# Ring gathers split into four separately signalled parts, a pacing semaphore from TensorE to GpSimd, and denser row-by-row fetches on the sync and scalar queues

A Trainium2 kernel in Tile, reviewed for correctness before it was run.

## The reference

~~~python
import numpy as np
import jax
import jax.numpy as jnp
def _softmax(x, axis=-1):
    return jax.nn.softmax(x, axis=axis)
def _gelu(x):
    return jax.nn.gelu(x, approximate=True)
def _silu(x):
    return jax.nn.silu(x)
def _sigmoid(x):
    return jax.nn.sigmoid(x)
def _layernorm(x, axis=-1, eps=1e-05):
    m = jnp.mean(x, axis=axis, keepdims=True)
    v = jnp.var(x, axis=axis, keepdims=True)
    return (x - m) / jnp.sqrt(v + eps)
def _scatter_add(tgt, idx, src, axis=0):
    return tgt.at[idx].add(src)
def _segment_sum(src, seg, n):
    return jax.ops.segment_sum(src, seg, n)
kernel_name = 'mk_gnn_preln_d1_gnn_r8_3d1fe4'
def setup_inputs(seed: int=0):
    np.random.seed(seed)
    _w = jnp.asarray
    def _rec_inputs():
        import jax
        import jax.numpy as jnp
        _gk = jax.random.key(seed)
        x = -0.0002117 + 1 * jax.random.normal(jax.random.fold_in(_gk, 1), (12500, 256), jnp.float32)
        src = jax.random.randint(jax.random.fold_in(_gk, 2), (200000,), 0, 12500, jnp.int32)
        dst = jax.random.randint(jax.random.fold_in(_gk, 3), (200000,), 0, 12500, jnp.int32)
        _o = jnp.argsort(dst, stable=True)
        src = src[_o]
        dst = dst[_o]
        return (x, src, dst)
    x, src, dst = _rec_inputs()
    def _L0_gnn_setup():
        import jax, jax.numpy as jnp
        import numpy as np
        N = 12500
        D = 256
        E = 37500
        BN_EPS = 1e-05
        def _batchnorm(x, gamma, beta):
            mean = jnp.mean(x, axis=0)
            var = jnp.var(x, axis=0)
            return (x - mean) * jax.lax.rsqrt(var + BN_EPS) * gamma + beta
        key = jax.random.key(seed)
        ks = jax.random.split(key, 8)
        h = jax.random.normal(ks[0], (N, D), dtype=jnp.float32)
        edge_index = jax.random.randint(ks[1], (2, E), 0, N, dtype=jnp.int64)
        W1 = jax.random.normal(ks[2], (D, 2 * D), dtype=jnp.float32) / np.sqrt(D)
        b1 = jnp.zeros((2 * D,), dtype=jnp.float32)
        g1 = jnp.ones((2 * D,), dtype=jnp.float32)
        bt1 = jnp.zeros((2 * D,), dtype=jnp.float32)
        W2 = jax.random.normal(ks[3], (2 * D, D), dtype=jnp.float32) / np.sqrt(2 * D)
        b2 = jnp.zeros((D,), dtype=jnp.float32)
        g2 = jnp.ones((D,), dtype=jnp.float32)
        bt2 = jnp.zeros((D,), dtype=jnp.float32)
        eps_gin = jnp.zeros((), dtype=jnp.float32)
        return {'h': h, 'edge_index': edge_index, 'W1': W1, 'b1': b1, 'g1': g1, 'bt1': bt1, 'W2': W2, 'b2': b2, 'g2': g2, 'bt2': bt2, 'eps_gin': eps_gin}
    _L0_gnn_all = _L0_gnn_setup()
    _L0_gnn_in = {k: v for k, v in _L0_gnn_all.items() if k in ('W1', 'b1', 'g1', 'bt1', 'W2', 'b2', 'g2', 'bt2', 'eps_gin')}
    del _L0_gnn_all
    return {'x': x, 'src': src, 'dst': dst, 'L0_gnn_W1': _L0_gnn_in['W1'], 'L0_gnn_b1': _L0_gnn_in['b1'], 'L0_gnn_g1': _L0_gnn_in['g1'], 'L0_gnn_bt1': _L0_gnn_in['bt1'], 'L0_gnn_W2': _L0_gnn_in['W2'], 'L0_gnn_b2': _L0_gnn_in['b2'], 'L0_gnn_g2': _L0_gnn_in['g2'], 'L0_gnn_bt2': _L0_gnn_in['bt2'], 'L0_gnn_eps_gin': _L0_gnn_in['eps_gin']}
def reference(x, src, dst, L0_gnn_W1, L0_gnn_b1, L0_gnn_g1, L0_gnn_bt1, L0_gnn_W2, L0_gnn_b2, L0_gnn_g2, L0_gnn_bt2, L0_gnn_eps_gin):
    import jax
    import jax.numpy as jnp
    def _L0_gnn_ref(h, edge_index, W1, b1, g1, bt1, W2, b2, g2, bt2, eps_gin):
        import jax, jax.numpy as jnp
        import numpy as np
        N = 12500
        D = 256
        E = 37500
        BN_EPS = 1e-05
        def _batchnorm(x, gamma, beta):
            mean = jnp.mean(x, axis=0)
            var = jnp.var(x, axis=0)
            return (x - mean) * jax.lax.rsqrt(var + BN_EPS) * gamma + beta
        src, dst = (edge_index[0], edge_index[1])
        agg = jax.ops.segment_sum(h[src], dst, num_segments=N)
        z = (1.0 + eps_gin) * h + agg
        t = jnp.dot(z, W1) + b1
        t = jax.nn.relu(_batchnorm(t, g1, bt1))
        conv_out = jnp.dot(t, W2) + b2
        out = jax.nn.relu(_batchnorm(conv_out + h, g2, bt2))
        return out
    edge_index = jnp.stack([src, dst])
    h = jnp.maximum(_layernorm(x, axis=-1), 0.0)
    x = x + _L0_gnn_ref(h, edge_index, L0_gnn_W1, L0_gnn_b1, L0_gnn_g1, L0_gnn_bt1, L0_gnn_W2, L0_gnn_b2, L0_gnn_g2, L0_gnn_bt2, L0_gnn_eps_gin)
    return x
_drawn_inputs = setup_inputs
def setup_inputs(seed=0):
    import zlib
    import numpy as np
    out = dict(_drawn_inputs(seed))
    spreads = {'L0_gnn_b1': (0.0, 0.8),
     'L0_gnn_g1': (1.0, 0.2),
     'L0_gnn_bt1': (0.0, 0.302),
     'L0_gnn_b2': (0.0, 0.8),
     'L0_gnn_g2': (1.0, 0.2),
     'L0_gnn_bt2': (0.0, 0.1)}
    factors = {}
    for name, (base, spread) in spreads.items():
        noise = np.random.default_rng([zlib.crc32(name.encode()), seed]).standard_normal(out[name].shape)
        drawn = base * np.exp(spread * noise) if base else spread * noise
        out[name] = jnp.asarray(drawn.astype(out[name].dtype))
    for name, factor in factors.items():
        out[name] = (out[name] * factor).astype(out[name].dtype)
    return out
~~~

## The kernel before

This version passed the check below.

Parts that the change does not touch are left out, as marked.

~~~python
import functools
from contextlib import ExitStack
import concourse.bass as bass
import concourse.tile as tile
from concourse import mybir
from concourse._compat import with_exitstack
F32 = mybir.dt.float32
F32R = mybir.dt.float32r
U8 = mybir.dt.uint8
I32 = mybir.dt.int32
AF = mybir.ActivationFunctionType
OP = mybir.AluOpType
PSUM = bass.MemoryType.PSUM
DRAM = bass.MemoryType.DRAM
P = 128
R = 4
EPS = 1e-5
GT = 12
MARGIN = 64
AHEAD = 4
LEAD = 30
EARLY = 2
FRONT = 2
RING = 4
LOW = 8
XIN = 1
PIECE = 32
SOONER = 7
SINGLES = (("sync", 33, 9), ("scalar", 37, 9))
COPIES = 2
GROUP = 4
GAHEAD = 3
CLOSE = 5
@with_exitstack
def kernel_body(
    ctx: ExitStack,
    tc: tile.TileContext,
    x: bass.AP,
    src: bass.AP,
    dst: bass.AP,
    w1: bass.AP,
    b1: bass.AP,
    g1: bass.AP,
    bt1: bass.AP,
    w2: bass.AP,
    b2: bass.AP,
    g2: bass.AP,
    bt2: bass.AP,
    eps_gin: bass.AP,
    out: bass.AP,
):
    nc = tc.nc
    N, D = x.shape
    E = src.shape[0]
    H = w1.shape[1]
    DC = D // P
    HC = H // P
    CH = P * R
    NCH = -(-N // CH)
    assert N % R == 0 and E // P >= LEAD * GT
    chunks = []
    for g in range(NCH):
        rows = min(CH, N - g * CH)
        chunks.append((g * CH, rows // R))
    NTILE = -(-E // P)
    full_tiles = E // P
    left = E - full_tiles * P
    NG = -(-NTILE // GT)
    assert max(LEAD, NCH) < NG - CLOSE
    STEP = -(-N * P * GT // E)
    WIDE = P + 2 * MARGIN
    NBLK = -(-max(NTILE, NG * GT) // P)
    PU = -(-max(NTILE, NG * GT) // NBLK)
    consts = ctx.enter_context(tc.tile_pool(name="consts", bufs=1))
    dram = ctx.enter_context(tc.tile_pool(name="dram", bufs=1, space=DRAM))
    h_one = dram.tile([N, D], F32, name="h_one")
    def move(eng, sb, table, g, store):
        n0, w = chunks[g]
        full = w - w % 16
        for p0, p1 in ((0, full), (full, w)):
# ... lines 81 to 83 left out
            if store:
                eng.dma_start(side, sb[p0:p1])
            else:
                eng.dma_start(sb[p0:p1], side)
    jp = consts.tile([P, P], I32, name="jp")
    nc.gpsimd.iota(jp, pattern=[[1, P]], base=0, channel_multiplier=-1)
    ident = consts.tile([P, P], F32, name="ident")
    diagonal = nc.vector.tensor_scalar(ident, jp, 0.0, None, op0=OP.is_equal)
    ones = consts.tile([P, 1], F32, name="ones")
    nc.vector.memset(ones, 1.0)
    epst = consts.tile([P, 1], F32, name="epst")
    nc.vector.memset(epst, EPS)
    srcT = consts.tile([P, NBLK * P], I32, name="srcT")
    dstT = consts.tile([P, NBLK * P], F32, name="dstT")
    shift = consts.tile([P, NG], F32, name="shift")
    base = consts.tile([P, NG], F32, name="base")
    flag = consts.tile([1, 1], I32, name="flag")
    col_i = consts.tile([P, WIDE], I32, name="col_i")
    row_i = consts.tile([P, 1], I32, name="row_i")
    srcE = consts.tile([P, EARLY * GT], I32, name="srcE")
    srcF = consts.tile([P, 1], I32, name="srcF")
    lands = [
        (consts.tile([P, LOW, D], F32, name=f"gta{k}"), consts.tile([P, GT - LOW, D], F32, name=f"gtb{k}"))
        for k in range(EARLY)
    ]
    early = [((0, LOW, a), (LOW, GT, b)) for a, b in lands]
    def slots(ga, t, n=1):
        for lo, hi, tile_ in ga:
            if lo <= t < hi:
                assert t + n <= hi
                return tile_[:, t - lo : t - lo + n, :]
    def slot(ga, t):
        return slots(ga, t)[:, 0, :]
    def relative(to, start):
        nc.vector.tensor_tensor(
# ... lines 119 to 123 left out
    gin = consts.tile([P, 1], F32, name="gin")
    gin1 = consts.tile([P, 1], F32, name="gin1")
    w1s = consts.tile([P, DC, H], F32, name="w1s")
    w2s = consts.tile([P, HC, D], F32, name="w2s")
    vec_list = [(b1, HC), (g1, HC), (bt1, HC), (b2, DC), (g2, DC), (bt2, DC)]
    VN = sum(n for _, n in vec_list)
    vrows = consts.tile([VN, P], F32, name="vrows")
    vcols = consts.tile([P, VN], F32, name="vcols")
# ... lines 132 to 137 left out
    with ExitStack() as es:
        raw = es.enter_context(tc.tile_pool(name="raw", bufs=1))
        ps_t = es.enter_context(tc.tile_pool(name="ps_t", bufs=3, space=PSUM))
        ps_v = es.enter_context(tc.tile_pool(name="ps_v", bufs=1, space=PSUM))
        PART = NBLK * P
# ... lines 143 to 146 left out
        ahead = raw.tile([EARLY * GT, P], I32, name="ahead")
        nc.sync.dma_start(ahead, src[: EARLY * GT * P].rearrange("(p e) -> p e", e=P))
        aheadf = raw.tile([EARLY * GT, P], F32, name="aheadf")
        with tc.issue_after(diagonal.ins):
            nc.vector.tensor_copy(aheadf, ahead)
        pe = ps_v.tile([P, EARLY * GT], F32, name="pe")
# ... lines 153 to 163 left out
        pv = ps_v.tile([P, VN], F32, name="pv")
        with tc.issue_after(turned.ins):
            nc.tensor.transpose(pv, vrows, ident[:VN, :VN])
        with tc.issue_after(placed.ins):
            nc.vector.tensor_scalar(gin1, gin, 1.0, None, op0=OP.add)
            raws = {}
            for name, arr in (("d", dst), ("s", src)):
                raws[name] = ti = raw.tile([P, PART], I32, name="rawi_" + name)
# ... lines 172 to 180 left out
            for name, to in (("d", dstT), ("s", srcT)):
                tf = raw.tile([P, PART], F32, name="rawf_" + name)
                columns = to[:, : PU * NBLK].rearrange("p (q b) -> p b q", b=NBLK)
                for b0 in range(0, NBLK, 4):
# ... lines 185 to 189 left out
                    pt = ps_t.tile([P, 4, P], F32, name="pt")
# ... lines 191 to 196 left out
        first = raw.tile([P, P], F32, name="first")
        nc.gpsimd.memset(first, 0.0)
        nc.gpsimd.memset(first[0:1, :], 1.0)
        pb = ps_v.tile([P, NG], F32, name="pb")
# ... lines 201 to 204 left out
        place = raw.tile([P, NG], I32, name="place")
# ... lines 206 to 217 left out
        rel = raw.tile([P, NG * GT], F32, name="rel")
        relative(rel, pb)
        below = raw.tile([P, NG * GT], F32, name="below")
        top = raw.tile([P, 3], F32, name="top")
        cnt = raw.tile([P, 6], F32, name="cnt")
        nc.vector.memset(cnt, 0.0)
        ends = raw.tile([P, 2], F32, name="ends")
        for k, end in enumerate((P, 2 * MARGIN + 1)):
            nc.vector.memset(ends[:, k : k + 1], float(1 - end))
        zero = raw.tile([P, 1], F32, name="zero")
# ... lines 228 to 241 left out
        pc = ps_v.tile([P, 6], F32, name="pc")
        nc.tensor.matmul(pc[:1, :], lhsT=ones, rhs=cnt, start=True, stop=True)
        both = raw.tile([1, 6], F32, name="both")
        nc.vector.tensor_copy(both, pc[:1, :])
        some = raw.tile([1, 1], F32, name="some")
# ... lines 247 to 249 left out
    st1 = consts.tile([P, HC, NCH, 6], F32, name="st1")
    st2 = consts.tile([P, DC, NCH, 6], F32, name="st2")
    mv1 = consts.tile([P, HC, 2], F32, name="mv1")
    mv2 = consts.tile([P, DC, 2], F32, name="mv2")
# ... lines 254 to 263 left out
    def norm(pool, st, mv, count, gamma, beta, bias, tag, upto=1):
        for f in range(count):
            nc.vector.bn_aggr(mv[:, f, :], st[:, f, upto - 1 :, :].rearrange("p g s -> p (g s)"))
        sc = pool.tile([P, count], F32, name="sc" + tag)
        of = pool.tile([P, count], F32, name="of" + tag)
        sd = pool.tile([P, count], F32, name="sd" + tag)
        mean = pool.tile([P, count], F32, name="mean" + tag)
# ... lines 271 to 287 left out
    def layernorm(ln, xt, w, ht):
        st = ln.tile([P, R, 6], F32, name="st")
        mv = ln.tile([P, R, 2], F32, name="mv")
# ... lines 291 to 293 left out
        sd = ln.tile([P, R], F32, name="sd")
        nc.scalar.activation(sd[:w], mv[:w, :, 1], AF.Sqrt, bias=epst[:w])
        rs = ln.tile([P, R], F32, name="rs")
        nc.vector.reciprocal(rs[:w], sd[:w])
        nb = ln.tile([P, R], F32, name="nb")
# ... lines 299 to 305 left out
    def fast():
# ... lines 307 to 310 left out
        def pieces(g):
            whole = sum(rows == P for _, rows in parts[g])
            yield 0, whole, P
            for c, rows in parts[g][whole:]:
                yield c, c + 1, rows
        def carry(eng, sb, table, g, store):
            n0 = chunks[g][0]
            for c0, c1, rows in pieces(g):
# ... lines 319 to 325 left out
        with ExitStack() as fs:
            keep = fs.enter_context(tc.tile_pool(name="keep", bufs=1))
            norm1 = [keep.tile([P, HC], F32, name=name) for name in ("sc1", "of1", "sd1", "mean1")]
# ... lines 329 to 333 left out
            h_cols = dram.tile([NCH, P, DC, CH], F32, name="h_cols")
            t_tab = dram.tile([NCH, P, HC, CH], F32, name="t_tab")
            h_one = dram.tile([N, D], F32, name="h_one")
            with ExitStack() as es:
                rows_pool = es.enter_context(tc.tile_pool(name="rows", bufs=RING))
                sel = es.enter_context(tc.tile_pool(name="sel", bufs=2))
                lines = es.enter_context(tc.tile_pool(name="lines", bufs=1))
                zcp = es.enter_context(tc.tile_pool(name="zc", bufs=4))
                tsp = es.enter_context(tc.tile_pool(name="ts", bufs=4))
                ps_i = es.enter_context(tc.tile_pool(name="ps_i", bufs=1, space=PSUM))
                ps_s = es.enter_context(tc.tile_pool(name="ps_s", bufs=2, space=PSUM))
                ps_z = es.enter_context(tc.tile_pool(name="ps_z", bufs=2, space=PSUM))
                ps_t = es.enter_context(tc.tile_pool(name="ps_t2", bufs=3, space=PSUM))
                es.enter_context(tc.manual_schedule())
                lead = [rows_pool.tile([P, 2 * GT, D], F32, name="gt") for _ in range(RING)]
# ... lines 349 to 355 left out
                near_pe = ps_i.tile([P, WIDE + NG], F32, name="col")
# ... lines 357 to 359 left out
                row = keep.tile([P, 1], F32, name="row")
                nc.vector.tensor_copy(row, row_i)
                relative(dstT, start)
                nc.vector.tensor_scalar(shift, shift, row, None, op0=OP.add)
                moments, scaled = {}, {}
                def look(v, pairs, tag, k):
                    n = 2 * pairs
                    st = sel.tile([P, n, 3], F32, name="st" + tag, bufs=3)
                    waited = tag == "g" and wait_for(k, nc.vector)
                    for c in reversed(range(0, n, 2)):
                        two = slots(v, c, 2)
                        reader = nc.vector.bn_stats(
                            st[:, c : c + 2, :].rearrange("p c s -> p (c s)"),
                            two.rearrange("p c d -> p d c"),
                        )
                        if waited:
                            behind(k, reader)
                            waited = False
                    moments[tag, k] = st
                def root(tag, k):
                    st = moments[tag, k]
                    sd = sel.tile([P, st.shape[1]], F32, name="sd" + tag, bufs=3)
                    nc.scalar.activation(sd, st[:, :, 2], AF.Sqrt, bias=epst, scale=1.0 / D)
                    moments[tag, k] = st, sd
                def scale(tag, k):
                    st, sd = moments.pop((tag, k))
                    n = st.shape[1]
                    rs = sel.tile([P, n], F32, name="rs" + tag, bufs=3)
                    nc.vector.reciprocal(rs, sd)
                    nb = sel.tile([P, n], F32, name="nb" + tag, bufs=3)
                    nc.vector.scalar_tensor_tensor(nb, st[:, :, 1], -1.0, rs, op0=OP.mult, op1=OP.mult)
                    scaled[tag, k] = rs, nb
                def relus(v, rows, to, tag, k):
                    rs, nb = scaled.pop((tag, k))
                    for c in reversed(range(rows)):
                        nc.scalar.activation(
                            slot(to, c), slot(v, c), AF.Relu, bias=nb[:, c : c + 1], scale=rs[:, c : c + 1]
                        )
                def relu_of(t, f):
                    part = t[:, f % DC, :]
                    nc.scalar.activation(part, part, AF.Relu, bias=of1[:, f : f + 1], scale=sc1[:, f : f + 1])
                xts, hts, pcs = {}, {}, {}
                def x_chunk(g):
                    if g >= NCH:
                        return
                    n = chunks[g][1] * R
                    xts[g] = x_places[g % 4]
                    if n < CH:
                        nc.vector.memset(xts[g], 0.0)
                    carry(nc.sync, xts[g], x, g, store=False)
                def look_chunk(g):
                    look(((0, R, xts[g]),), -(-len(parts[g]) // 2), "c", g)
                def h_chunk(g):
                    hts[g] = h_places[g % 3]
                    n = len(parts[g])
                    relus(((0, R, xts.pop(g)),), n, ((0, R, hts[g]),), "c", g)
                    x_chunk(g + 3)
                def h_rows(g):
                    carry(nc.sync, hts[g], h_one, g, store=True)
                def turn(g):
                    ht = hts.pop(g)
                    pcs[g] = []
                    for d in range(DC):
                        ph = ps_t.tile([P, CH], F32, name="ph")
                        for c in range(len(parts[g])):
                            nc.tensor.transpose(
                                ph[:, c * P : (c + 1) * P], ht[:, c, d * P : (d + 1) * P], ident
                            )
                        pcs[g].append(ph)
                def turn_out(g):
                    n = chunks[g][1] * R
                    hc = col_places[g % 2]
                    for d, ph in enumerate(pcs.pop(g)):
                        if d % 2:
                            nc.scalar.copy(hc[:, d, :n], ph[:, :n])
                        else:
                            nc.vector.tensor_copy(hc[:, d, :n], ph[:, :n])
                    nc.sync.dma_start(h_cols[g, :, :, :n], hc[:, :, :n])
                groups = [(t0, min(GT, NTILE - t0)) for t0 in range(0, NTILE, GT)]
                gathered = {i: early[i] for i in range(EARLY)}
                landing = [tc.alloc_semaphore(f"whole{k}") for k in range(AHEAD + 1 + RING)]
                inside = tc.alloc_semaphore("inside")
                uses, arrival = [0] * len(landing), {}
                def place_of(i):
                    return i % (AHEAD + 1) if i < LEAD else AHEAD + 1 + i % RING
# ... lines 445 to 447 left out
                alone, due = {}, {}
                for name, i0, every in SINGLES:
                    for k in range(NG):
                        if i0 + int(k * every) < NG - 5:
                            alone.setdefault(i0 + int(k * every), []).append((name, every))
                ROW = D * 4
# ... lines 454 to 456 left out
                for j in range(max(len(names) for names in alone.values())):
                    nodes = lines.tile([lots, P], I32, name=f"starts{j}")
                    e0 = (opening * GT + j) * P
                    nc.sync.dma_start(
                        nodes, bass.AP(tensor=src.tensor, offset=src.offset + e0, ap=[[GT * P, lots], [1, P]])
                    )
                    nc.vector.tensor_scalar(nodes, nodes, float(ROW), None, op0=OP.mult)
                    starts.append(nodes)
                h_bytes = h_one.rearrange("n d -> (n d)").bitcast(U8)
                arrived = [tc.alloc_semaphore(f"arrived{k}") for k in range(len(singles_at))]
                placing = {}
                for i in sorted(alone):
                    for j, (name, every) in enumerate(alone[i]):
                        m = len(placing)
                        placing[i, j] = m % len(singles_at), m // len(singles_at) + 1
                        for q in range(P // PIECE):
                            due.setdefault((name, i - SOONER + int(q * every * PIECE / P)), []).append((i, j, q * PIECE))
                def fetch(name, step):
                    eng = getattr(nc, name)
                    for i, j, q in due.pop((name, step), ()):
                        k, _ = placing[i, j]
                        place, c = singles_at[k]
                        k_line = i - opening
                        _, ats = nc.values_load_multi_w_load_instructions(
                            starts[j][k_line : k_line + 1, q : q + PIECE], engines=[eng.engine],
                            min_val=0, max_val=(N - 1) * ROW, skip_runtime_bounds_check_because="src names nodes",
                        )
                        for r, at in enumerate(ats):
                            single = eng.dma_start(
                                place[q + r : q + r + 1, c, :].bitcast(U8),
                                h_bytes[bass.ds(at, ROW)].rearrange("(o b) -> o b", o=1),
                            )
                            tc.no_tile_sem_insts.add(single.ins.name)
                            tc.add_to_no_dep_group(f"single{i}_{j}", single.ins)
                            single.then_inc(arrived[k], 16)
                def gather(i):
                    t0, n = groups[i]
                    a = len(alone.get(i, ()))
                    k = i % (AHEAD + 1)
                    if i >= LEAD:
                        pair = rows_pool.tile([P, 2 * GT, D], F32, name="gt")
                        ga = [(a, GT, pair[:, a:GT, :])]
                        for j in range(a):
                            place, c = singles_at[placing[i, j][0]]
                            ga.append((j, j + 1, place[:, c : c + 1, :]))
                    elif k < EARLY:
                        ga = early[k]
                    else:
                        ga = ((0, GT, singles[k - EARLY]),)
                    for t in reversed(range(t0 + a, t0 + n)):
                        rows = left if t == full_tiles else P
                        fetch = nc.gpsimd.indirect_dma_start(
                            out=slot(ga, t - t0)[:rows], out_offset=None, in_=x if i < LEAD else h_one,
                            in_offset=bass.IndirectOffsetOnAxis(ap=srcT[:rows, t : t + 1], axis=0),
                        )
                        if i < NG - 2:
                            tc.no_tile_sem_insts.add(fetch.ins.name)
                            tc.add_to_no_dep_group(f"rows{i}", fetch.ins)
                            fetch.then_inc(inside if t > t0 + a else landing[place_of(i)], 16)
                    if i < NG - 2:
                        uses[place_of(i)] += 1
                        arrival[i] = landing[place_of(i)], 16 * uses[place_of(i)]
                    gathered[i] = ga
                def wait_for(i, eng):
                    if i in arrival:
                        eng.wait_ge(*arrival.pop(i))
                        return True
                def behind(i, reader):
                    tc.declare_no_dep(reader.ins, group=f"rows{i}", reason="its engine waits for the group's semaphore")
                    tc.declare_fence(reader.ins, group=f"rows{i}")
                def span(i):
                    return STEP * i - MARGIN, STEP * i - MARGIN + WIDE
                def width(i):
                    return min(WIDE, N - span(i)[0])
                def reach(i):
                    lo, hi = span(i)
                    return range(max(lo, 0) // CH, -(-min(hi, N) // CH))
                zc, ohs, summed, zss, ats, placed, slices = {}, {}, {}, {}, {}, {}, {}
                def z_load(c):
                    n = chunks[c][1] * R
                    zc[c] = zcp.tile([P, DC, CH], F32, name="zc")
                    nc.sync.dma_start(zc[c][:, :, :n], h_cols[c, :, :, :n])
                def z_scale(c):
                    n = chunks[c][1] * R
                    nc.scalar.activation(zc[c][:, :, :n], zc[c][:, :, :n], AF.Copy, scale=gin1)
                def edges(i):
                    t0, n = groups[i]
                    ohs[i] = sel.tile([P, GT, P], F32, name="oh", bufs=FRONT + 2)
                    oh = ohs[i][:, :n, :]
                    nc.vector.tensor_tensor(
                        oh,
                        col[:, :P].unsqueeze(1).to_broadcast([P, n, P]),
                        dstT[:, t0 : t0 + n].unsqueeze(2).to_broadcast([P, n, P]),
                        op=OP.is_equal,
                    )
                halves = []
                def sum_place(i):
                    if not halves:
                        pair = ps_s.tile([P, 2, D], F32, name="ps")
                        halves.extend((pair[:, 1, :], pair[:, 0, :]))
                    return halves.pop()
                def sums(i, among=()):
                    t0, n = groups[i]
                    ga, oh = gathered.pop(i), ohs.pop(i)
                    waited = wait_for(i, nc.tensor)
                    ps = sum_place(i)
                    a = sum((i, j) in placing for j in range(n))
                    order = list(reversed(range(a + 1, n))) + list(reversed(range(a))) + [a]
                    at = {(k + 1) * n // (len(among) + 1): work for k, work in enumerate(among)}
                    for k, j in enumerate(order):
                        if k in at:
                            at[k]()
                        rows = left if t0 + j == full_tiles else P
                        lhsT, rhs = oh[:rows, j, :], slot(ga, j)[:rows]
                        if (i, j) in placing:
                            place, use = placing[i, j]
                            nc.tensor.wait_ge(arrived[place], 16 * P * use)
                        part = nc.tensor.matmul(ps, lhsT=lhsT, rhs=rhs, start=(j == order[0]), stop=(j == order[-1]))
                        if waited:
                            behind(i, part)
                            waited = False
                        if (i, j) in placing:
                            tc.declare_no_dep(part.ins, group=f"single{i}_{j}", reason="TensorE waits for their own semaphore")
                            tc.declare_fence(part.ins, group=f"single{i}_{j}")
                    summed[i] = ps
                def edges_at(i):
                    t0, n = groups[i]
                    w = width(i)
                    off = sel.tile([P, 1], F32, name="off")
                    nc.vector.tensor_sub(off, shift[:, i : i + 1], row)
                    to = sel.tile([P, GT], F32, name="to")
                    nc.vector.tensor_scalar(to[:, :n], dstT[:, t0 : t0 + n], off, None, op0=OP.add)
                    ohs[i] = []
                    per = GT * P // w
                    for k in range(0, n, per):
                        m = min(per, n - k)
                        oh = sel.tile([P, GT, P], F32, name="oh", bufs=FRONT + 2)
# ... lines 594 to 601 left out
                def sums_at(i, among=()):
                    t0, n = groups[i]
                    ga, oh, w = gathered.pop(i), ohs.pop(i), width(i)
                    if i < NG - 1:
                        pz = [ps_s.tile([P, 2, D], F32, name="ps")[:, 0, :] for _ in range(DC)]
                    else:
                        pz = [ps_z.tile([P, DC, WIDE], F32, name="pz2")[:, 0, :] for _ in range(DC)]
                    at = {k * n // (len(among) + 1): work for k, work in enumerate(among, 1)}
                    for j in reversed(range(n)):
                        if n - 1 - j in at:
                            at[n - 1 - j]()
                        rows = left if t0 + j == full_tiles else P
                        for d in range(DC):
                            nc.tensor.matmul(
                                pz[d][:, :w], lhsT=slot(ga, j)[:rows, d * P : (d + 1) * P], rhs=oh[j][:rows],
                                start=(j == n - 1), stop=(j == 0),
                            )
                    placed[i] = pz
                def hold(i):
                    zss[i] = sel.tile([P, D], F32, name="zs", bufs=3)
                    copy = nc.vector.tensor_copy if i >= LEAD else nc.scalar.copy
                    copy(zss[i], summed.pop(i))
                def spots(i):
                    ats[i] = sel.tile([P, WIDE], F32, name="at", bufs=3)
                    n = width(i)
                    nc.vector.tensor_scalar(ats[i][:, :n], col[:, :n], shift[:, i : i + 1], None, op0=OP.is_equal)
                def put(i):
                    zs, at = zss.pop(i), ats.pop(i)
                    pz = ps_z.tile([P, DC, WIDE], F32, name="pz2")
                    n = width(i)
                    for d in range(DC):
                        nc.tensor.matmul(
                            pz[:, d, :n], lhsT=zs[:, d * P : (d + 1) * P], rhs=at[:, :n], start=True, stop=True
                        )
                    placed[i] = pz
                def add(i):
                    lo, hi = span(i)
                    pz = placed.pop(i)
                    for c in reach(i):
                        a, b = max(lo, c * CH, 0), min(hi, (c + 1) * CH, N)
                        side = zc[c][:, :, a - c * CH : b - c * CH]
                        if isinstance(pz, list):
                            for d in range(DC):
                                nc.vector.tensor_add(side[:, d, :], pz[d][:, a - lo : b - lo], side[:, d, :])
                            continue
                        nc.vector.tensor_add(side, pz[:, :, a - lo : b - lo], side)
                def slice_of(c, f):
                    n = chunks[c][1] * R
                    if c == NCH - 1 and f >= 2:
                        ph = ps_z.tile([P, DC, WIDE], F32, name="pz2").rearrange("p d w -> p (d w)")
                    else:
                        ph = ps_t.tile([P, CH], F32, name="ph")
                    for d in range(DC):
                        nc.tensor.matmul(
                            ph[:, :n], lhsT=w1s[:, d, f * P : (f + 1) * P],
                            rhs=zc[c][:, d, :n], start=(d == 0), stop=(d == DC - 1),
# ... lines 658 to 661 left out
                def take(c, f, copy=nc.scalar.copy):
                    n = chunks[c][1] * R
                    ph = slices.pop((c, f))
                    nc.vector.bn_stats(st1[:, f, c, :], ph[:, :n])
                    keep_t(c, f, ph, copy, nc.scalar)
                def keep_t(c, f, ph, copy, eng):
                    n = chunks[c][1] * R
                    ts = tsp.tile([P, CH], F32, name="ts")
# ... lines 670 to 765 left out
                DIRECT = NG - 2
# ... lines 767 to 814 left out
            tin = fs.enter_context(tc.tile_pool(name="tin", bufs=1, reuse_waits="tile"))
            ax, az, by, bv = ([], [], [], [])
            for k in range(2):
                for side, name in ((ax, "ax"), (az, "az"), (by, "by"), (bv, "bv")):
                    side.append(tin.tile([P, DC, CH], F32, name=f"{name}{k}"))
            ax.append(tin.tile([P, DC, CH], F32, name="ax2"))
            mid = tin.tile([P, DC, CH], F32, name="mid")
            cuts = tin.tile([P, 2, CH], F32, name="cuts")
            both = tin.tile([P, 2, CH], F32, name="third")
            third = both[:, 0, :]
            mix = tin.tile([P, 4, DC, P], F32, name="mix")
            last_t = tin.tile([P, chunks[-1][1] * R], F32, name="last_t")
            late = fs.enter_context(tc.tile_pool(name="late", bufs=1, reuse_waits="tile"))
            assert NCH % 2 and all(w == P for _, w in chunks[:-1])
            twos = [late.tile([P, DC, 2 * CH], F32, name=f"yT{k}") for k in range(NCH // 2)]
            yT = [twos[g // 2][:, :, g % 2 * CH : (g % 2 + 1) * CH] for g in range(NCH - 1)]
            yT.append(late.tile([P, DC, chunks[-1][1] * R], F32, name="yT_last"))
            xin = fs.enter_context(tc.tile_pool(name="xin", bufs=XIN, reuse_waits="tile"))
            xrs = {}
            def rows_in(flat, at=0, c=R):
                return flat[:, at : at + c * D].rearrange("p (c d) -> p c d", d=D)
            def by_four(eng, sb, table, g, store):
                if len(parts[g]) < R:
                    carry(eng, sb, table, g, store)
# ... lines 839 to 845 left out
            with tc.tile_pool(name="ps_y", bufs=2, space=PSUM, reuse_waits="tile") as ps_y:
# ... lines 847 to 853 left out
                PAIRS = NCH // 2
# ... lines 855 to 858 left out
                def raw(p):
                    return (ax[p % 3], az[p % 2], by[p % 2], bv[p % 2]) if p else pair0
                def t_load(p, part):
                    g, f = 2 * p + part // 2, part % 2 * DC
                    nc.sync.dma_start(raw(p)[part], t_tab[g, :, f : f + DC, :])
                def relu(p, part):
                    t = raw(p)[part]
                    for k in range(DC):
# ... lines 867 to 869 left out
                        )
                def h_load(eng, g):
                    eng.dma_start(yT[g], h_cols[g, :, :, : chunks[g][1] * R])
                def x_load(eng, g, place):
                    xrs[g] = place
                    by_four(eng, place, x, g, store=False)
                def flat(t):
                    return t.rearrange("p a b -> p (a b)")
                places = [xin.tile([P, R, D], F32, name="xr") for _ in range(XIN)]
# ... lines 879 to 885 left out
                def one():
                    return ps_y.tile([P, CH], F32, name="one")
                def two(name, bufs):
                    return ps_y.tile([P, DC, CH], F32, name=name, bufs=bufs)
# ... lines 890 to 1015 left out
                norm2 = [late.tile([P, DC], F32, name=name) for name in ("sc2", "of2", "sd2", "mean2")]
                sc2, of2 = norm2[:2]
                def relu_out(y, d, eng=nc.scalar):
                    sc, of = sc2[:, d : d + 1], of2[:, d : d + 1]
                    if eng is nc.vector:
# ... lines 1021 to 1034 left out
            with tc.tile_pool(name="ps_o", bufs=4, space=PSUM, reuse_waits="tile") as ps_o:
# ... lines 1036 to 1048 left out
                for g in order[:4]:
                    turned[g] = ps_o.tile([P, R, D], F32, name="po")
                    turn_back(g, 0)
                for k, g in enumerate(order):
# ... lines 1053 to 1056 left out
                    if k >= 4:
                        turned[g] = ps_o.tile([P, R, D], F32, name="po")
# ... lines 1059 to 1078 left out
    def general():
        NT = -(-(N + P + 1) // P) * P
        agg = [dram.tile([NT, D], F32, name=f"agg{k}") for k in range(COPIES)]
        with ExitStack() as gs_:
            keep = gs_.enter_context(tc.tile_pool(name="gkeep", bufs=1))
            lower = keep.tile([P, P], F32, name="lower")
            nc.vector.tensor_scalar(lower, jp, 0.0, None, op0=OP.is_le)
            spare_i = keep.tile([P, 1], I32, name="spare_i")
            nc.gpsimd.iota(spare_i, pattern=[[0, 1]], base=N, channel_multiplier=1)
            spare = keep.tile([P, 1], F32, name="spare")
            nc.vector.tensor_copy(spare, spare_i)
            awayT = keep.tile([P, NBLK * P], F32, name="awayT")
            if left:
                full = keep.tile([P, 1], F32, name="full")
# ... lines 1093 to 1096 left out
            with tc.tile_pool(name="gln", bufs=3) as ln, tc.tile_pool(name="zer", bufs=1) as zp:
                ZW = 10 * D
                zeros = zp.tile([P, ZW], F32, name="zeros")
# ... lines 1100 to 1111 left out
                for g in range(NCH):
                    w = chunks[g][1]
                    xt = ln.tile([P, R, D], F32, name="gxt")
                    move(nc.sync, xt, x, g, store=False)
                    ht = ln.tile([P, R, D], F32, name="ght")
                    layernorm(ln, xt, w, ht)
                    move(nc.sync, ht, h_one, g, store=True)
                    hg = ln.tile([P, R, D], F32, name="hg")
                    nc.scalar.activation(hg[:w], ht[:w], AF.Copy, scale=gin1[:w])
                    move(nc.scalar, hg, agg[0], g, store=True)
            with ExitStack() as es:
                ps_row = es.enter_context(tc.tile_pool(name="ps_row", bufs=2, space=PSUM))
                ps_sum = es.enter_context(tc.tile_pool(name="ps_sum", bufs=4, space=PSUM))
                gat = es.enter_context(tc.tile_pool(name="ggat", bufs=(GAHEAD + 2) * GROUP))
                sel = es.enter_context(tc.tile_pool(name="gsel", bufs=3))
                acc = es.enter_context(tc.tile_pool(name="acc", bufs=4))
# ... lines 1128 to 1130 left out
                def gather(i):
                    t0, n = groups[i]
                    gs = []
                    for t in range(t0, t0 + n):
                        gt = gat.tile([P, D], F32, name="ggt")
# ... lines 1136 to 1141 left out
                def add_up(i):
                    q, n = groups[i]
                    row = ps_row.tile([P, GROUP, P], F32, name="row")
# ... lines 1145 to 1148 left out
                    same = sel.tile([P, GROUP, P], F32, name="same")
                    cnt = sel.tile([P, GROUP], F32, name="gcnt")
# ... lines 1151 to 1155 left out
                    shift = sel.tile([P, GROUP], F32, name="shift")
# ... lines 1157 to 1159 left out
                    idx = sel.tile([P, GROUP], I32, name="idx", bufs=4)
# ... lines 1161 to 1163 left out
                    for j0 in range(0, n, 2):
                        m = min(2, n - j0)
                        ps = ps_sum.tile([P, 2, D], F32, name="ps")
# ... lines 1167 to 1170 left out
                        sm = acc.tile([P, 2, D], F32, name="sm")
# ... lines 1172 to 1185 left out
            zT = [keep.tile([P, DC, w * R], F32, name=f"zT{g}") for g, (_, w) in enumerate(chunks)]
            with tc.tile_pool(name="zin", bufs=3) as zin, tc.tile_pool(
                name="gps_z", bufs=2, space=PSUM
            ) as ps_z, tc.tile_pool(name="gps_h", bufs=4, space=PSUM) as ps_h:
                for g in range(NCH):
# ... lines 1191 to 1193 left out
                    for k in range(COPIES):
                        zt = zin.tile([P, R, D], F32, name=f"zin{k}")
# ... lines 1196 to 1199 left out
                    pz = ps_z.tile([P, DC, CH], F32, name="gpz")
# ... lines 1201 to 1207 left out
                    for f in range(HC):
                        ph = ps_h.tile([P, CH], F32, name="gph")
# ... lines 1210 to 1216 left out
            with tc.tile_pool(name="hin", bufs=3) as hin, tc.tile_pool(name="gtsb", bufs=2) as tsb, tc.tile_pool(
                name="ps_h2", bufs=4, space=PSUM
            ) as ps_h, tc.tile_pool(name="gps_y", bufs=4, space=PSUM) as ps_y:
                for g in range(NCH):
                    w = chunks[g][1]
                    n = w * R
                    hh = hin.tile([P, R, D], F32, name="hh")
                    move(nc.sync, hh, h_one, g, store=False)
                    tT = tsb.tile([P, HC, CH], F32, name="gtT")
                    for f in range(HC):
                        ph = ps_h.tile([P, CH], F32, name="ph2")
# ... lines 1228 to 1235 left out
                    for d in range(DC):
                        py = ps_y.tile([P, CH], F32, name="gpy")
# ... lines 1238 to 1250 left out
            with tc.tile_pool(name="gxin", bufs=4) as xin, tc.tile_pool(name="gysb", bufs=3) as ysb, tc.tile_pool(
                name="gps_o", bufs=3, space=PSUM
            ) as ps_o:
                for g in range(NCH):
                    w = chunks[g][1]
                    n = w * R
                    xt = xin.tile([P, R, D], F32, name="gxr")
                    move(nc.sync, xt, x, g, store=False)
                    yr = ysb.tile([P, DC, CH], F32, name="gyr")
# ... lines 1260 to 1263 left out
                    po = ps_o.tile([P, R, D], F32, name="gpo")
# ... lines 1265 to 1269 left out
                    ot = ysb.tile([P, R, D], F32, name="got")
# ... lines 1271 to 1277 left out
_INS = [
# ... lines 1279 to 1281 left out
def kernel(**inputs):
# ... lines 1283 to 1289 left out
    for name in _INS:
# ... lines 1291 to 1294 left out
        args.append(nc.dram_tensor(f"in_{name}_dram", a.shape, _mybir.dt.from_np(a.dtype), kind="ExternalInput").ap())
    shape = tuple(inputs["x"].shape)
    args.append(nc.dram_tensor("out_0_dram", shape, _mybir.dt.float32, kind="ExternalOutput").ap())
# ... lines 1298 to 1302 left out
~~~

## The change

From group `LEAD` on, each group's gather of twelve tiles is split into `PARTS = 4` parts. Each part has its own landing semaphore, so TensorE can start on the first three tiles before the rest have landed. TensorE counts finished parts in `summed_up`, and from group `SETTLED` on GpSimd waits on that count, which keeps at most `CLOSELY = 5` parts in flight. `SINGLES` now moves one tile of every second group onto the sync and scalar queues, taking load off the software-generated gathers.

~~~diff
--- before.py
+++ after.py
@@ -25,9 +25,12 @@
 LOW = 8
 XIN = 1
 PIECE = 32
 SOONER = 7
-SINGLES = (("sync", 33, 9), ("scalar", 37, 9))
+PARTS = 4
+CLOSELY = 5
+SETTLED = 38
+SINGLES = (("sync", 33, 4), ("scalar", 35, 4))
 COPIES = 2
 GROUP = 4
 GAHEAD = 3
 CLOSE = 5
@@ -436,13 +439,20 @@
                             nc.vector.tensor_copy(hc[:, d, :n], ph[:, :n])
                     nc.sync.dma_start(h_cols[g, :, :, :n], hc[:, :, :n])
                 groups = [(t0, min(GT, NTILE - t0)) for t0 in range(0, NTILE, GT)]
                 gathered = {i: early[i] for i in range(EARLY)}
-                landing = [tc.alloc_semaphore(f"whole{k}") for k in range(AHEAD + 1 + RING)]
+                landing = [tc.alloc_semaphore(f"whole{k}") for k in range(AHEAD + 1 + RING * PARTS)]
+                summed_up = tc.alloc_semaphore("summed_up")
                 inside = tc.alloc_semaphore("inside")
                 uses, arrival = [0] * len(landing), {}
-                def place_of(i):
-                    return i % (AHEAD + 1) if i < LEAD else AHEAD + 1 + i % RING
+                def place_of(i, part=0):
+                    return i % (AHEAD + 1) if i < LEAD else AHEAD + 1 + i % RING * PARTS + part
+                def parts_of(i, a, n):
+                    rows = list(reversed(range(a, n)))
+                    if not LEAD <= i < NG - 2:
+                        return [rows]
+                    size = -(-len(rows) // PARTS)
+                    return [rows[k * size : (k + 1) * size] for k in range(PARTS)]
                 singles_at = [
                     (tile_, c) for tile_ in lands[0] for c in range(tile_.shape[1])
                 ]
                 alone, due = {}, {}
@@ -502,29 +512,33 @@
                     elif k < EARLY:
                         ga = early[k]
                     else:
                         ga = ((0, GT, singles[k - EARLY]),)
-                    for t in reversed(range(t0 + a, t0 + n)):
-                        rows = left if t == full_tiles else P
-                        fetch = nc.gpsimd.indirect_dma_start(
-                            out=slot(ga, t - t0)[:rows], out_offset=None, in_=x if i < LEAD else h_one,
-                            in_offset=bass.IndirectOffsetOnAxis(ap=srcT[:rows, t : t + 1], axis=0),
-                        )
+                    for part, members in enumerate(parts_of(i, a, n)):
+                        if SETTLED <= i < NG - 2:
+                            nc.gpsimd.wait_ge(summed_up, PARTS * (i - LEAD) + part - CLOSELY + 1)
+                        for j in members:
+                            t = t0 + j
+                            rows = left if t == full_tiles else P
+                            fetch = nc.gpsimd.indirect_dma_start(
+                                out=slot(ga, j)[:rows], out_offset=None, in_=x if i < LEAD else h_one,
+                                in_offset=bass.IndirectOffsetOnAxis(ap=srcT[:rows, t : t + 1], axis=0),
+                            )
+                            if i < NG - 2:
+                                tc.no_tile_sem_insts.add(fetch.ins.name)
+                                tc.add_to_no_dep_group(f"rows{i}_{part}", fetch.ins)
+                                fetch.then_inc(landing[place_of(i, part)] if j == members[-1] else inside, 16)
                         if i < NG - 2:
-                            tc.no_tile_sem_insts.add(fetch.ins.name)
-                            tc.add_to_no_dep_group(f"rows{i}", fetch.ins)
-                            fetch.then_inc(inside if t > t0 + a else landing[place_of(i)], 16)
-                    if i < NG - 2:
-                        uses[place_of(i)] += 1
-                        arrival[i] = landing[place_of(i)], 16 * uses[place_of(i)]
+                            uses[place_of(i, part)] += 1
+                            arrival[i, part] = landing[place_of(i, part)], 16 * uses[place_of(i, part)]
                     gathered[i] = ga
-                def wait_for(i, eng):
-                    if i in arrival:
-                        eng.wait_ge(*arrival.pop(i))
+                def wait_for(i, eng, part=0):
+                    if (i, part) in arrival:
+                        eng.wait_ge(*arrival.pop((i, part)))
                         return True
-                def behind(i, reader):
-                    tc.declare_no_dep(reader.ins, group=f"rows{i}", reason="its engine waits for the group's semaphore")
-                    tc.declare_fence(reader.ins, group=f"rows{i}")
+                def behind(i, reader, part=0):
+                    tc.declare_no_dep(reader.ins, group=f"rows{i}_{part}", reason="its engine waits for their semaphore")
+                    tc.declare_fence(reader.ins, group=f"rows{i}_{part}")
                 def span(i):
                     return STEP * i - MARGIN, STEP * i - MARGIN + WIDE
                 def width(i):
                     return min(WIDE, N - span(i)[0])
@@ -557,25 +571,31 @@
                     return halves.pop()
                 def sums(i, among=()):
                     t0, n = groups[i]
                     ga, oh = gathered.pop(i), ohs.pop(i)
-                    waited = wait_for(i, nc.tensor)
                     ps = sum_place(i)
                     a = sum((i, j) in placing for j in range(n))
                     order = list(reversed(range(a + 1, n))) + list(reversed(range(a))) + [a]
+                    opens, closes = {}, set()
+                    if i >= LEAD or (i, 0) in arrival:
+                        for part, members in enumerate(parts_of(i, a, n)):
+                            opens[members[0]] = part
+                            closes.add(members[-1])
                     at = {(k + 1) * n // (len(among) + 1): work for k, work in enumerate(among)}
                     for k, j in enumerate(order):
                         if k in at:
                             at[k]()
+                        waited = j in opens and wait_for(i, nc.tensor, opens[j])
                         rows = left if t0 + j == full_tiles else P
                         lhsT, rhs = oh[:rows, j, :], slot(ga, j)[:rows]
                         if (i, j) in placing:
                             place, use = placing[i, j]
                             nc.tensor.wait_ge(arrived[place], 16 * P * use)
                         part = nc.tensor.matmul(ps, lhsT=lhsT, rhs=rhs, start=(j == order[0]), stop=(j == order[-1]))
                         if waited:
-                            behind(i, part)
-                            waited = False
+                            behind(i, part, opens[j])
+                        if i >= LEAD and j in closes:
+                            nc.tensor.sem_inc(summed_up, 1)
                         if (i, j) in placing:
                             tc.declare_no_dep(part.ins, group=f"single{i}_{j}", reason="TensorE waits for their own semaphore")
                             tc.declare_fence(part.ins, group=f"single{i}_{j}")
                     summed[i] = ps
~~~

## The check

The check is the build for the chip, then a run in the instruction-level simulator with its race detector on. The run must end, and the outputs must be finite and agree with the reference within bounds. The ways it can end:

A. it passes
B. a data race: two accesses to the same memory (SBUF, PSUM or DRAM) that nothing orders, a PSUM bank conflict among them
C. a semaphore race: a wait that different increments can meet, or an increment or clear that is not ordered with a wait and can change what the wait sees
D. deadlock or hang: instructions wait on each other for ever, whether the build finds the cycle, the simulator stops, or the run times out
E. NaN or inf turns up in an output or on the way
F. wrong values: finite, but they differ from the reference by more than the check allows
G. a read of memory that was never written or still holds another tile's data, or an access out of bounds
H. the build refuses the kernel: no space, an operand or instruction that the hardware rules do not allow, or a check of the builder such as low-precision accumulation
I. the chip stops the program with an error

## The review, before the run

Sizes: NTILE = 1563, NG = 131, and gathers 2..128 use raw semaphores. Groups 30..128 are split into parts and have n = 12.

**Parts, gather against sum.** Both sides call `parts_of(i, a, n)` with the same `a`.
- With a = 0 the parts are [11,10,9], [8,7,6], [5,4,3], [2,1,0]. With a = 1 the last part is [2,1].
- For a = 1 the matmul order is 11..2, 0, 1. Openers 11, 8, 5, 2 and closers 9, 6, 3, 1 fall in order, and the single at j = 0 sits inside the last part behind its own `arrived` wait.
- Each part's wait stands before its first matmul. `behind(i, part, opens[j])` names the group that `add_to_no_dep_group(f"rows{i}_{part}", ...)` filled. `part` holds the instruction by then, but the index comes from `opens[j]`.

**Landing semaphores.** `AHEAD + 1 + i % RING * PARTS + part` parses as (i % 4)·4 + part, so indices run 5..20 of 21.
- Only the part's last gather increments its landing semaphore. That gather covers the earlier ones of the part, as it did for twelve. The Trainium skill's DMA page says all 16 engines post on a software-generated DMA, and each post lands after that engine's earlier writes.
- Group i+4 reuses the semaphore only after its writes have waited for group i's matmuls, which follow group i's waits. No wait can be met by the wrong use.

**Reuse of ring tiles.** The fetches lose only their Tile increments and keep their Tile waits. Each part has a fence matmul, so releasing the tile still covers all gathers. `sem_inc` on TensorE may run before the matmul completes: the skill's PSUM page says a sequencer increment is no completion signal. Here it only paces. Gather (i,p) stays at most five parts ahead, while the ring is sixteen parts deep and ordered by Tile.

**`summed_up` counts.** Part m = 4(i−30)+p waits for m−4.
- The first wait is 28 at i = 38, which means groups 30..36 are done. The last is 391 at i = 128, part 3, against 396 increments.
- One engine increments in order and nothing clears the count in the loop, so a ≥ wait is unambiguous.

**Deadlock.** This deserves the least trust, because the GpSimd wait can stand in the code before the TensorE increment it needs.
- Gather (i,p) needs at most part p−1 of group i−1. That part needs gathers already ahead on GpSimd, one-hot tiles from VectorE and singles from the other queues.
- Beyond `LEAD`, only `sums(i)` and later work consume gather i. In the lines shown, no other engine waits for GpSimd in between, so there is no cycle. Groups 129 and 130 are not paced and keep Tile semaphores.

**Singles.** The groups are 33, 37, …, 125 on sync and 35, 39, …, 123 on scalar: 47 in all, never two in one group.
- Pieces fall at steps i−7..i−4, so each queue has at most one 32-row piece per step, as before.
- Twelve slots repeat every 24 groups. The overwrite is at step i+17, long after `sums(i)`, and it waits for the matmul that read the slot. Slot parity keeps each semaphore on one queue.
- Waits reach 16·128·4 = 8192.
- The earliest step is still 26 on sync. Scalar moves from 30 to 28, still after the point where sync already read a complete `h_one`. The `fetch` call sites are not shown; a scalar call that began only at step 30 would leave rows of group 35's single unfetched. Sync already started at 26, so a common call is likely.
- `starts` should span 93 rows, under 128. Offsets up to 12499·1024 stay below 2^24, so the fp32 multiply is exact.

**Lead groups.** `wait_for(k, nc.vector)` and `behind(k, reader)` default to part 0, which matches their single part. `sums` finds no arrival left for them and skips.

**Space and numerics.** No tile of note is added. Semaphores declared here go from 22 to 35. Matmul order and PSUM start/stop flags follow the same `order` logic, so fp32 sums differ only in rounding.

Chances: A 78%, B 4%, C 4%, D 8%, E 1%, F 2%, G 1%, H 2%, I 0%.

Forecast: A

## The result

The version passed the check. It also gave the right result on a Trainium2 chip.

## Why

No earlier try of this change and no run with a part left out is shown. The run shows that the whole holds; which line carries which order is read from the code.

**Parts match on both sides.** `gather` and `sums` both iterate `parts_of(i, a, n)`. With `a = 0` the parts are 11–9, 8–6, 5–3 and 2–0. With `a = 1` the last part is 2 and 1, and the matmul order is 11..2, 0, 1. Each opener therefore comes before the rest of its part, and each closer (9, 6, 3, then 0 or 1) comes last in it. If `sums` had split a different row list, a matmul could have read tiles still in flight (not run).

**The index given to `behind`.** `part` is a loop variable first and the matmul afterwards. `behind(i, part, opens[j])` takes the number from `opens`, so the fence names the group made by `f"rows{i}_{part}"` in `gather`. Had `part` been passed as the number, it would have held the matmul, and the name would not have matched (not run).

**One increment for three gathers.** `fetch.then_inc(landing[place_of(i, part)] if j == members[-1] else inside, 16)` puts only the last gather of a part on the landing semaphore; the others increment `inside`. This rests on the rule the review cites: each engine's post lands after that engine's earlier writes. The kernel before did the same with up to twelve gathers.

**Landing semaphores.** `AHEAD + 1 + i % RING * PARTS + part` gives 5..20 of 21, apart from the lead groups' 0..4. From group `LEAD` on, a semaphore's target of `16 * uses` grows by one use every four groups.

**Pacing.** Part m = 4(i−30)+part waits for m−4. The first value is 28 at group 38 and the last is 391 at group 128, against 396 increments from groups 30..128.

The order of the calls `gather(i)` and `sums(i-1)` lies in lines left out, so the GpSimd wait cannot be placed before or after the increment it needs. In either order the newest part needed is m−5. TensorE's wait for that part is met by gathers that stand earlier in GpSimd's own queue. Without `- CLOSELY` the wait would ask for the part it is about to fetch, and GpSimd would never go on (not run).

**Ring reuse.** `nc.tensor.sem_inc(summed_up, 1)` follows the matmul and need not mean that it has completed. It does not have to. The pacing wait starts only at `SETTLED = 38`, yet with `RING = 4` the slots of groups 30..33 are already being written again by groups 34..37. Those reuses have no `summed_up` wait, and the race detector accepted them, so another order exists there. The natural reading is that Tile still places waits on the gathers listed in `no_tile_sem_insts`.

**Singles.** Groups 33, 35, …, 125 make 47 singles over 12 slots. A slot returns after 24 groups, with its next fetch at step i+17, and its parity keeps each `arrived` semaphore on one queue. The scalar queue's first fetch moves from step 30 to 28. The call sites are left out, but had they missed those steps, `nc.tensor.wait_ge(arrived[place], 16 * P * use)` could not have been met; the run ended, so they were reached.

**Not settled.** No line shown states what `no_tile_sem_insts` does to waits. Whether `CLOSELY` or `SETTLED` could be smaller was not run, and no timing is shown.

## On a chip

A simulator pass leaves open whether, on real queues, the last gather's increment follows the data of the part's earlier gathers, which increment only `inside`, on all 16 engines. The Trainium skill's page "DMA: Bandwidth & Descriptors" supports that order, through increments written after all earlier writes of the same engine. The right result on a Trainium2 chip agrees with it but does not prove it for every timing.

## The review in hindsight

The forecast was right. Two of the steps that carry it are the count "The first wait is 28 at i = 38 […] The last is 391 at i = 128, part 3, against 396 increments", and the check that the last part's opener and closer stay in order when a single sits at j = 0.

One support was thinner than it sounds. "The fetches lose only their Tile increments and keep their Tile waits" was stated without a line behind it. A firmer argument was in the kernel before: it reused the same ring with the same `no_tile_sem_insts` and no `summed_up` at all, and it passed. The constants agree: groups 34..37 reuse ring slots before `SETTLED = 38`, so the order there cannot come from `summed_up`.

"`sums` finds no arrival left for them and skips" also rests on calls left out. `wait_for` itself tests `if (i, part) in arrival`, so `sums` waits if an arrival is left and skips if none is. The doubt about scalar fetches at step 28 was fairly marked, and the ended run answers it.

## What to carry to other kernels

When a transfer group is split into parts with a semaphore each, list the members of every part on the producer's side and in the consumer's order, including the shortened case, and check that each part opens with a wait and closes last. For a pacing semaphore, compute the first and last wait values against the total increments, and check that the newest increment needed does not depend, directly or through other engines, on work that stands behind the wait in the waiting engine's queue. Do not let a sequencer increment with no covering wait or drain before it stand as proof that an engine instruction has completed; find what else orders the reuse of the buffer.
